# A change to a kernel

A Trainium2 kernel in raw Bass. Each change is traced through the code before it is run; then its result is given, and at the end why.

## The inputs

From the reference program:

~~~python
kernel_name = 'mk_flamingo_gated_d2_seqx_r8_4a60b0'
~~~

The reference program's inputs, by name, type and shape:

~~~text
x: float32 [32, 56, 256]
ctx_1024: float32 [32, 1500, 128]
mask_BxS2_bf1: bool [32, 1500]
g_xattn: float32 [2]
g_ffn: float32 [2]
L0_xattn_Wq: float32 [256, 256]
L0_xattn_bq: float32 [256]
L0_xattn_Wk: float32 [128, 256]
L0_xattn_bk: float32 [256]
L0_xattn_Wv: float32 [128, 256]
L0_xattn_bv: float32 [256]
L0_xattn_Wkv_dca: float32 [128, 512]
L0_xattn_bkv_dca: float32 [512]
L0_xattn_qn_w: float32 [16]
L0_xattn_qn_b: float32 [16]
L0_xattn_kn_w: float32 [16]
L0_xattn_kn_b: float32 [16]
L0_xattn_kn_dca_w: float32 [16]
L0_xattn_kn_dca_b: float32 [16]
L0_xattn_Wo: float32 [256, 256]
L0_xattn_bo: float32 [256]
L0_ffn_w_gate: float32 [704, 256]
L0_ffn_w_up: float32 [704, 256]
L0_ffn_w_down: float32 [256, 704]
L0_ffn_up_reorder_index: int32 [256]
L0_ffn_down_reorder_index: int32 [704]
L1_xattn_Wq: float32 [256, 2048]
L1_xattn_Wk: float32 [128, 1024]
L1_xattn_Wv: float32 [128, 1024]
L1_xattn_Wo: float32 [2048, 256]
L1_ffn_w_gate: float32 [256, 8]
L1_ffn_w1: float32 [8, 256, 1024]
L1_ffn_w2: float32 [8, 1024, 256]
~~~

## The kernel

This version passes the check below. Parts that the changes do not touch are left out, as marked.

~~~python
from contextlib import ExitStack
import concourse.bass as bass
from concourse import mybir
from concourse.alu_op_type import AluOpType as ALU
ACT = mybir.ActivationFunctionType
AX = mybir.AxisListType
F32 = mybir.dt.float32
BF16 = mybir.dt.bfloat16
F16 = mybir.dt.float16
U32 = mybir.dt.uint32
I32 = mybir.dt.int32
U8 = mybir.dt.uint8
# ... lines 13 to 20 left out
BANK = 512
# ... lines 22 to 27 left out
HD0 = 16
DCA = 16
# ... lines 30 to 32 left out
SPAN0 = 4 * CH0
STEP0 = (MAIN - SPAN0) // 2
DUP0 = SPAN0 - STEP0
SCALE0 = HD0 ** -0.5
HPAIRS = HEADS // 2
PARTS = 3 * 2 * HD0
VW = HD0 + 1
PW = 2 * VW
# ... lines 41 to 56 left out
        self.start, at = {}, {"n": 0, **{r: 0 for r in free}}
        for part in ("pro", "first", "mid", "last", "epi"):
# ... lines 59 to 94 left out
class Chain:
    def __init__(self, eng, sem):
        self.eng, self.sem, self.n = eng, sem, 0
    def mark(self, ins):
        ins.then_inc(self.sem, 1)
        self.n += 1
        return self.n
    def settle(self):
        self.eng.wait_ge(self.sem, self.n)
class Kit:
# ... lines 105 to 113 left out
    def bank(self, n, rows, cols, at=0):
        lo = n * BANK + at
        return self.psum[rows[0]:rows[1], lo:lo + cols]
    def banks(self, n, count, rows, cols):
        return self.psum[rows[0]:rows[1], n * BANK:(n + count) * BANK].rearrange(
            "p (b c) -> p b c", c=BANK)[:, :, 0:cols]
def make_persistent(k):
    k.psum = k.keep.enter_context(k.nc.psum_tensor("psum", [P, 8 * BANK], F32))
# ... lines 122 to 144 left out
    with ExitStack() as s:
# ... lines 146 to 149 left out
        with ExitStack() as s0:
            k.values_a = k.sbuf(s0, "values_a", [CH0, CHUNKS, HPAIRS * PW])
            k.rows_raw = k.sbuf(s0, "rows_raw", [CH0, CHUNKS, DC])
            k.sums_t = k.sbuf(s0, "sums_t", [P, HALF])
            k.sums_dt = k.sbuf(s0, "sums_dt", [P, HALF])
    k.sbuf(k.keep, "norm_area", [P, NT * D + DK * TOK])
class Turner:
# ... lines 157 to 179 left out
    def copy_scalar(self, a):
        k = self.k
        for g in range(NT // 4):
            a.wait_ge(self.turned, self.base + g + 1)
            a.activation(k.normed_t[:, 0, g * 4 * TT:(g + 1) * 4 * TT], self._group(g, 0),
                         ACT.Identity).then_inc(self.copied_a, 1)
# ... lines 186 to 194 left out
class Norm(Turner):
# ... lines 196 to 206 left out
    def vector(self, v, chain):
# ... lines 208 to 210 left out
        chain.settle()
        for t in range(NT):
            chain.mark(v.bn_aggr(k.moments[:, t, :], k.bn[:, t, :]))
        chain.settle()
# ... lines 215 to 218 left out
        chain.settle()
        chain.mark(v.tensor_tensor(k.newton2[:, :], k.newton[:, :], k.rough[:, :], ALU.mult))
        chain.settle()
        chain.mark(v.tensor_scalar(k.newton[:, :], k.newton2[:, :], -0.5, 1.5, ALU.mult, ALU.add))
        chain.settle()
        chain.mark(v.tensor_tensor(k.rstd[:, :], k.newton[:, :], k.rough[:, :], ALU.mult))
        chain.settle()
        for t in range(NT):
            v.tensor_scalar(k.normed[:, t, :], k.resid[:, t, :], k.moments[:, t, 0:1],
                            k.rstd[:, t:t + 1], ALU.subtract, ALU.mult).then_inc(self.tile, 1)
# ... lines 229 to 234 left out
def layer0_memory(k, s):
# ... lines 236 to 244 left out
    k.col_parity = sb("col_parity", [TT, 2])
    k.rep16 = sb("rep16", [HD0, P])
    k.small16 = sb("small16", [HD0, 6])
    k.lnwb = sb("lnwb", [P, 6])
    k.bias_in = sb("bias_in", [P, 6])
    k.bias_c = sb("bias_c", [P, 6])
    k.bv_in = sb("bv_in", [P, 4])
    k.bv_sum = sb("bv_sum", [P, 2])
    k.bo_row = sb("bo_row", [1, D])
    k.bo_b = sb("bo_b", [TT, D])
    k.q_stack = sb("q_stack", [PARTS, HPAIRS, TOK], F16)
    k.q_diag = [sb(f"q_diag{i}", [P, HPAIRS, 2, SEQ], F16) for i in range(2)]
    k.key_stack = [sb(f"key_stack{i}", [P, HPAIRS, 3, BANK], F16) for i in range(2)]
    k.key_hi = sb("key_hi", [P, 2, 3, BANK], F16)
    k.key_lo = sb("key_lo", [P, 2, 3, BANK], F16)
    with ExitStack() as tmp:
        k.wq = k.sbuf(tmp, "wq", [P, DK, D])
        k.wo0 = k.sbuf(tmp, "wo0", [P, DK, D])
        k.bv_cols = k.sbuf(tmp, "bv_cols", [P, 2, TT])
        k.q_all = k.sbuf(tmp, "q_all", [P, 2, TOK])
        k.q_hi = k.sbuf(tmp, "q_hi", [P, 2, TOK], F16)
        k.q_lo = k.sbuf(tmp, "q_lo", [P, 2, TOK], F16)
        k.qtmp, k.qsq, k.qlog, k.qrs, k.qhat = (k.sbuf(tmp, name, [P, 2, 4 * TT]) for name in (
            "qtmp", "qsq", "qlog", "qrs", "qhat"))
    k.values = [k.values_a, sb("values_b", [CH0, CHUNKS, HPAIRS * PW])]
    k.kc = sb("kc", [P, 2, 3, BANK])
    k.ksq = sb("ksq", [P, 3, BANK])
    k.krs = sb("krs", [P, 3, BANK])
    k.values_d = [sb(f"values_d{i}", [DCA, HPAIRS * PW]) for i in range(2)]
    k.rows_d = sb("rows_d", [DCA, DC])
    k.ctx_t = sb("ctx_t", [DC, 3, BANK])
    k.maxima = sb("maxima", [TT, HPAIRS, 4])
    k.shift_col = sb("shift_col", [TT, 2, HPAIRS], BF16)
    k.probs_d = sb("probs_d", [DCA, 2, HALF])
    k.rsum, k.rpar, k.rsum_d, k.rpar_d = (sb(n, [TT, HPAIRS, 2]) for n in ("rsum", "rpar", "rsum_d", "rpar_d"))
    k.parts, k.parts_d = (sb(n, [TT, HPAIRS, 2, HD0]) for n in ("parts", "parts_d"))
    k.att_d, k.att_half, k.att = (sb(n, [TT, HPAIRS, HD0]) for n in ("att_d", "att_half", "att"))
    k.att_t = sb("att_t", [P, 2, 2, SEQ])
    k.ytmp = sb("ytmp", [TT, D])
def setup(k):
    nc, i = k.nc, k.i
    norm = k.norm.start()
    (ld_x, ld_small, ld_w, consts, pool_own, w_ready, pe_small, small_ready, q_full, q_cen, q_log,
     q_rstd, q_var, q_hat, q_done, vec, gates_rd, stacked, act_own, q_read) = k.sems(
        "ld_x", "ld_small", "ld_w", "consts", "pool_own", "w_ready", "pe_small", "small_ready",
        "q_full", "q_cen", "q_log", "q_rstd", "q_var", "q_hat", "q_done", "vec", "gates_rd",
        "stacked", "act_own", "q_read")
    k.vec = vec
    N_SMALL = 6 + 3 + 2 + 1 + 4
    GROUP = 4 * TT
    with nc.Block() as block:
        @block.sync
        def _(sp):
            x_tiles = i["x"].rearrange("(t b) s d -> (b s) t d", b=2)
            sp.dma_start(k.resid[:, 0:8, :], x_tiles[:, 0:8, :]).then_inc(ld_x, 16)
            sp.dma_start(k.resid[:, 8:16, :], x_tiles[:, 8:16, :]).then_inc(ld_x, 16)
            sp.dma_start(k.wq[:, :, :], i["L0_xattn_Wq"].rearrange("(c p) n -> p c n", p=P)).then_inc(ld_w, 16)
            sp.dma_start(k.wk[:, :], i["L0_xattn_Wk"]).then_inc(ld_w, 16)
            sp.dma_start(k.wkv_d[:, :], i["L0_xattn_Wkv_dca"]).then_inc(ld_w, 16)
            sp.dma_start(k.wv[:, :], i["L0_xattn_Wv"]).then_inc(ld_w, 16)
            sp.dma_start(k.wo0[:, :, :], i["L0_xattn_Wo"].rearrange("(c p) n -> p c n", p=P)).then_inc(ld_w, 16)
# ... lines 306 to 313 stand in the diff
                                     src[32 * p:32 * p + 32, h, :]).then_inc(stacked, 16)
            sp.wait_ge(stacked, 16 * 3 * HPAIRS)
        @block.gpsimd
        def _(g):
            g.memset(k.ident[:, :], 0.0).then_inc(pool_own, 1)
            g.memset(k.same_head[:, :], 1.0 / HD0).then_inc(pool_own, 1)
            g.memset(k.row_parity3[:, :, :], 1.0).then_inc(pool_own, 1)
            g.memset(k.col_parity[:, :], 1.0).then_inc(pool_own, 1)
            g.memset(k.rep16[:, :], 0.0).then_inc(pool_own, 1)
            g.wait_ge(pool_own, 5)
            g.affine_select(out=k.ident[:, :], in_=k.ident[:, :], compare_op=ALU.not_equal, fill=1.0,
                            base=0, pattern=[[-1, P]], channel_multiplier=1).then_inc(pool_own, 1)
            heads = k.same_head[:, :].rearrange("p (e d) -> p e d", d=HD0)
            blocks = ((heads, HD0, [[-HD0, 8], [0, HD0]]), (k.row_parity3[:, :, :], HD0, [[-2 * HD0, 3], [-HD0, 2]]),
                      (k.col_parity[:, :], SEQ, [[-SEQ, 2]]))
            for ap, _height, first in blocks:
                g.affine_select(out=ap, in_=ap, compare_op=ALU.is_ge, fill=0.0, base=0, pattern=first,
                                channel_multiplier=1).then_inc(pool_own, 1)
            rep = k.rep16[:, :].rearrange("p (e d) -> p e d", d=HD0)
            g.affine_select(out=rep, in_=rep, compare_op=ALU.not_equal, fill=1.0, base=0,
                            pattern=[[0, 8], [-1, HD0]], channel_multiplier=1).then_inc(pool_own, 1)
            g.wait_ge(pool_own, 10)
            for ap, height, first in blocks:
                g.affine_select(out=ap, in_=ap, compare_op=ALU.is_ge, fill=0.0, base=height - 1,
                                pattern=[[-step, n] for step, n in first], channel_multiplier=-1
                                ).then_inc(pool_own, 1)
            g.tensor_copy(k.ident_bf[:, :], k.ident[:, :]).then_inc(pool_own, 1)
            g.memset(k.ones_row[:, :], 1.0).then_inc(pool_own, 1)
            g.memset(k.eps_ln[:, :], LN_EPS).then_inc(pool_own, 1)
            g.memset(k.eps_qk[:, :], QK_EPS).then_inc(pool_own, 1)
            g.wait_ge(pool_own, 17)
            for n, name in enumerate(("qn_w", "qn_b", "kn_w", "kn_b", "kn_dca_w", "kn_dca_b")):
                g.dma_start(k.small16[:, n:n + 1],
                            i["L0_xattn_" + name].rearrange("(d o) -> d o", o=1)).then_inc(ld_small, 16)
            rows = lambda v: v.rearrange("(c p) -> p c", p=P)
            g.dma_start(k.bias_in[:, 0:2], rows(i["L0_xattn_bq"]), allow_slow_non_contiguous=True).then_inc(ld_small, 16)
            g.dma_start(k.bias_in[:, 2:4], rows(i["L0_xattn_bk"]), allow_slow_non_contiguous=True).then_inc(ld_small, 16)
            g.dma_start(k.bias_in[:, 4:6], rows(i["L0_xattn_bkv_dca"][0:D]), allow_slow_non_contiguous=True).then_inc(ld_small, 16)
            g.dma_start(k.bv_in[:, 0:2], rows(i["L0_xattn_bv"]), allow_slow_non_contiguous=True).then_inc(ld_small, 16)
            g.dma_start(k.bv_in[:, 2:4], rows(i["L0_xattn_bkv_dca"][D:2 * D]), allow_slow_non_contiguous=True).then_inc(ld_small, 16)
            g.dma_start(k.bo_row[:, :], i["L0_xattn_bo"].rearrange("(o d) -> o d", o=1)).then_inc(ld_small, 16)
            g.dma_start(k.gates_raw[:, 0:2], i["g_xattn"].rearrange("(o d) -> o d", o=1)).then_inc(ld_small, 16)
            g.dma_start(k.gates_raw[:, 2:4], i["g_ffn"].rearrange("(o d) -> o d", o=1)).then_inc(ld_small, 16)
            for n in range(2):
                tail = k.key_stack[n][PARTS:P, :, :, :]
                g.memset(tail, 0.0).then_inc(consts, 1)
                g.memset(k.q_diag[n][PARTS:P, :, :, :], 0.0).then_inc(consts, 1)
                g.wait_ge(consts, 2 + 5 * n)
                g.memset(k.key_stack[n][PARTS:PARTS + 2, :, 2, SPAN0:BANK], 1.0).then_inc(consts, 1)
                g.wait_ge(consts, 3 + 5 * n)
                g.memset(k.key_stack[n][PARTS:PARTS + 1, :, 2, SPAN0:BANK], 0.0).then_inc(consts, 1)
                g.memset(k.key_stack[n][PARTS:PARTS + 1, :, :, 0:SPAN0], 1.0).then_inc(consts, 1)
            g.wait_ge(consts, 10)
        @block.vector
        def _(v):
            chain = Chain(v, vec)
            v.wait_ge(ld_w, 16 * (5 + HPAIRS))
            groups = ((k.wq[:, 0, :], 0), (k.wq[:, 1, :], 1), (k.wk[:, :], 2), (k.wkv_d[:, 0:D], 3))
            for w, n in groups:
                chain.mark(v.tensor_reduce(k.wmean[:, n, :], w.rearrange("p (h d) -> p h d", d=HD0),
                                           AX.X, ALU.add))
            chain.settle()
            chain.mark(v.tensor_scalar(k.wmean[:, :, :], k.wmean[:, :, :], 1.0 / HD0, None, ALU.mult))
            chain.settle()
            for w, n in groups:
                w3 = w.rearrange("p (h d) -> p h d", d=HD0)
                v.tensor_tensor(w3, w3, k.wmean[:, n, :].unsqueeze(2).to_broadcast([P, HEADS, HD0]),
                                ALU.subtract).then_inc(w_ready, 1)
            v.wait_ge(pool_own, 17)
            chain.mark(v.tensor_tensor(k.row_parity[:, :], k.row_parity3[:, 0, :], k.row_parity3[:, 1, :], ALU.add))
            chain.settle()
            chain.mark(v.tensor_tensor(k.row_parity[:, :], k.row_parity[:, :], k.row_parity3[:, 2, :], ALU.add))
            v.wait_ge(ld_small, 16 * 14)
            chain.mark(v.tensor_tensor(k.bv_sum[:, :], k.bv_in[:, 0:2], k.bv_in[:, 2:4], ALU.add))
            chain.settle()
            v.tensor_copy(k.bv_cols[:, :, :], k.bv_sum[:, :].unsqueeze(2).to_broadcast([P, 2, TT])
                          ).then_inc(small_ready, 1)
            v.wait_ge(ld_x, 32)
            norm.vector(v, chain)
            v.wait_ge(ld_small, 16 * 14)
            v.wait_ge(pe_small, 1)
            v.tensor_copy(k.lnwb[:, :], k.bank(4, (0, P), 6)).then_inc(small_ready, 1)
            v.tensor_tensor(k.bias_c[:, :], k.bias_in[:, :], k.bank(4, (0, P), 6, 8), ALU.subtract
                            ).then_inc(small_ready, 1)
            v.tensor_copy(k.bo_b[:, :], k.bank(5, (0, TT), D)).then_inc(small_ready, 1)
# ... lines 399 to 405 stand in the diff
                                ALU.mult).then_inc(q_hat, 1)
# ... lines 407 to 417 stand in the diff
            pe.wait_ge(ld_small, 16 * 14)
            pe.wait_ge(gates_rd, 1)
            pe.matmul(k.bank(4, (0, P), 6), k.rep16[:, :], k.small16[:, :], start=True, stop=True)
            pe.matmul(k.bank(4, (0, P), 6, 8), k.same_head[:, :], k.bias_in[:, :], start=True, stop=True)
            pe.matmul(k.bank(4, (0, P), 4, 16), k.ones_row[:, :], k.gates_th[:, :], start=True, stop=True)
            pe.wait_ge(ld_w, 16 * (5 + HPAIRS))
            pe.wait_ge(small_ready, 1)
            for h in range(2):
                pe.matmul(k.bank(5, (0, TT), D), k.bv_cols[:, h, :], k.wo0[:, h, :], start=(h == 0), stop=False)
            pe.matmul(k.bank(5, (0, TT), D), k.ones_row[:, 0:TT], k.bo_row[:, :], start=False,
                      stop=True).then_inc(pe_small, 1)
            norm.tensor(pe)
            norm.wait_all(pe)
# ... lines 431 to 437 stand in the diff
                    for c in range(DK):
                        last = pe.matmul(q, k.wq[:, c, h * P:(h + 1) * P],
                                         k.normed_t[:, c, g * GROUP:(g + 1) * GROUP],
                                         start=(c == 0), stop=(c == DK - 1))
                    last.then_inc(q_full, 1)
                if n >= 1:
                    m = n - 1
                    pe.wait_ge(q_cen, m + 1)
                    if m >= 2:
                        pe.wait_ge(q_log, m - 1)
                    pe.matmul(k.bank(2 + m % 2, (0, P), GROUP), k.same_head[:, :], k.qsq[:, m % 2, :],
                              start=True, stop=True).then_inc(q_var, 1)
        @block.scalar
# ... lines 451 to 471 stand in the diff
                    a.wait_ge(q_var, m + 1)
                    a.activation(k.qlog[:, m % 2, :], k.bank(2 + m % 2, (0, P), GROUP), ACT.Ln,
                                 bias=k.eps_qk[:, 0:1]).then_inc(q_log, 1)
                    a.wait_ge(q_log, m + 1)
                    if m >= 2:
                        a.wait_ge(q_hat, m - 1)
                    a.activation(k.qrs[:, m % 2, :], k.qlog[:, m % 2, :], ACT.Exp, scale=-0.5
                                 ).then_inc(q_rstd, 1)
PREP0 = ["T", "K0", "V0", "K1", "V1", "W0", "W1", "WD"] + [f"M{m}" for m in range(HPAIRS)] + ["R"]
SLOTS0 = {0: (["SD"], ["T"]), 1: (["PD"], ["K0"]), 2: (["OT"], ["V0"]), 3: (["ODT"], ["K1"]),
          4: (["C"], ["V1"]), 5: (["Y"], ["W0"]), 6: (["W1"], ["WD"]), 7: (["M0"], ["M1"]),
          8: (["M2"], ["M3"]), 9: (["M4"], ["M5"]), 10: (["M6"], ["M7"]), 11: (["R"], [])}
def runs0(part, odd, unit):
    if unit == "Y" and odd:
        return False
    if part == "first" and not odd and unit in ("OT", "C", "Y"):
        return False
    return not (part == "last" and odd and unit in PREP0)
def pieces0(unit):
    if unit in ("PD", "OT", "ODT", "Y"):
        return 1, "v"
    if unit in ("C", "WD"):
        return 1, "a"
    if unit in ("SD", "R"):
        return 2, "a" if unit == "SD" else "v"
    return 3, "v" if unit[0] == "M" else "a"
def expand0(units):
    return [((odd, u, n), pieces0(u)[1]) for odd, u in units for n in range(pieces0(u)[0])]
def order0(part):
    return expand0([(odd, u) for odd in range(2) for j in range(CHUNKS) for side in SLOTS0[j] for u in side
                    if runs0(part, odd, u)])
def pair_loop(eng, body):
    body("first", 0)
    with eng.Fori(1, PAIRS - 1) as pair:
        body("mid", pair)
    body("last", PAIRS - 1)
def layer0_attention(k):
    nc, i = k.nc, k.i
    (full, free_a, free_v, s_full, shift_done, exp_done, pv_done, rstd, khat, keys_fin, hi_done, lo_done, q_ready, dup_rows, row_ready,
     o_read, rs_own, rsd_own, att_ready, resid_done, loaded, consts) = k.sems(*("a0_" + n for n in (
         "shared_full", "shared_free_a", "shared_free_v", "scores_full", "shift_done", "exp_done", "pv_done", "rstd", "khat", "keys_fin", "hi_done",
         "lo_done", "q_ready", "dup_rows", "row_ready", "o_read", "rs_own", "rsd_own", "att_ready", "resid_done",
         "loaded", "consts")))
    ring = Ring(full, {"a": free_a, "v": free_v}, pro=expand0([(1, u) for u in PREP0]), first=order0("first"),
                mid=order0("mid"), last=order0("last"), epi=expand0([(0, u) for u in ("OT", "C", "Y")]))
    stacked = k.sems("a0_stacked0", "a0_stacked1")
    LOADS = 4
    STACKS = 12
    CONSTS = 8
    S, O, SHARED = 0, 4, 5
    def spans(b):
        return [(0, SPAN0, 0)] + ([(SPAN0, BANK, 1)] if b == 2 else [])
    def scores_bank(j, rows):
        return k.banks(S + 2 * (j % 2), 2, rows, HALF)
    def chunk_cols(j):
        return j // 4, (j % 4) * CH0
    def pair_block(bank, m):
        at = 64 * (m % 2)
        return k.bank(bank, (at, at + PW), TT, (m // 2) * TT)
    with nc.Block() as block:
        @block.sync
        def _(sp):
            def load(batch):
                for b in range(3):
                    sp.dma_start(
                        k.rows_raw[:, 4 * b:4 * b + 4, :],
                        i["ctx"][bass.ds(batch, 1), b * STEP0:b * STEP0 + SPAN0, :].rearrange(
# ... lines 539 to 569 left out
        def _(pe):
            def weighted(bank, values, probs, n, start, stop):
                flat = probs[0:n, :, :].rearrange("p h c -> p (h c)")
                for m in range(HPAIRS):
                    last = pe.matmul(pair_block(bank, m), values[:, m * PW:(m + 1) * PW],
# ... lines 575 to 583 left out
            def piece(part, pair, key, batch):
# ... lines 585 to 588 left out
                if name == "T":
# ... lines 590 to 593 left out
                    if b == 2:
                        last = pe.transpose(k.bank(at, (0, P), DCA, SPAN0), k.rows_d[:, :],
# ... lines 596 to 602 left out
                elif name[0] == "V":
                    last = pe.matmul(k.bank(at, (0, P), BANK), k.same_head[:, :], k.ksq[:, b, :],
                                     start=True, stop=True)
                elif name == "WD":
                    last = pe.matmul(k.bank(at, (0, DCA), D), k.ctx_t[:, 2, SPAN0:BANK],
# ... lines 608 to 625 left out
                elif name == "SD":
                    last = scored(k.bank(at, (0, DCA), HALF), b, odd, 2, slice(SPAN0, BANK))
                elif name == "PD":
                    pe.wait_ge(free_a, ring.was_read(part, pair, (odd, "SD", 1)))
                    last = weighted(at, k.values_d[odd], k.probs_d, DCA, True, True)
                elif name in ("OT", "ODT"):
                    src = k.sums_t if name == "OT" else k.sums_dt
# ... lines 633 to 636 left out
                    for n in range(HPAIRS // 2):
                        last = pe.transpose(k.bank(at, (0, TT), PSPAN, n * P), src[0:PSPAN, n * TT:(n + 1) * TT],
# ... lines 639 to 656 left out
            def scores(part, batch, odd, j):
# ... lines 658 to 662 left out
                for half in range(2):
                    last = scored(scores_bank(j, (0, CH0))[:, half, :], half, odd, b, slice(c, c + CH0))
                last.then_inc(s_full, 1)
            def values(batch, odd, j):
# ... lines 667 to 670 left out
                weighted(O, k.values[odd][:, j, :], k.probs[j % 2], CH0, j == 0, j == CHUNKS - 1
                         ).then_inc(pv_done, 1)
            def body(part, pair):
                for odd in range(2):
                    batch = 2 * pair + odd
                    for j in range(CHUNKS):
# ... lines 677 to 681 left out
                        if j > 0:
                            values(batch, odd, j - 1)
                        elif not (part == "first" and odd == 0):
                            values(batch - 1, 1 - odd, CHUNKS - 1)
# ... lines 686 to 692 left out
            values(BATCH - 1, 1, CHUNKS - 1)
            for name in ("OT", "C", "Y"):
                unit("epi", PAIRS, 0, name, BATCH)
        def read_values(copy, name, b, nxt, at):
            if name == "WD":
                dst, src = k.values_d[nxt][:, :], k.bank(at, (0, DCA), D)
                return copy(dst.rearrange("p (h s) -> p h s", s=VW)[:, :, 0:HD0],
                            src.rearrange("p (h d) -> p h d", d=HD0))
            j = 6 * int(name[1]) + 2 * b
            dst, src = k.values[nxt][:, j:j + 2, :], k.bank(at, (0, CH0), 2 * D)
            return copy(dst.rearrange("p j (h s) -> p (j h) s", s=VW)[:, :, 0:HD0],
                        src.rearrange("p (g d) -> p g d", d=HD0))
        @block.scalar
        def _(a):
            def unit(part, pair, odd, name, batch):
                for b in range(pieces0(name)[0]):
# ... lines 709 to 711 left out
                    if name == "T":
                        n = spans(b)[-1][1]
                        last = a.activation(k.ctx_t[:, b, 0:n], k.bank(at, (0, P), n), ACT.Identity)
                    elif name[0] == "K":
                        h = int(name[1])
                        for dst, f in ((k.kc[:, h, b, :], ACT.Identity), (k.ksq[:, b, :], ACT.Square)):
                            for lo, hi, dca in spans(b):
                                c = (4 if dca else 2) + h
                                last = a.activation(dst[:, lo:hi], k.bank(at, (0, P), hi - lo, lo), f,
                                                    bias=k.bias_c[:, c:c + 1])
                    elif name[0] == "V":
                        if b == 0:
                            at_least(a, khat, 2 * (batch + 1) + int(name[1]))
                        last = a.activation(k.krs[:, b, :], k.bank(at, (0, P), BANK), ACT.Ln,
                                            bias=k.eps_qk[:, 0:1])
                    elif name[0] == "W":
                        last = read_values(lambda o, s: a.activation(o, s, ACT.Identity), name, b, 1 - odd, at)
                    elif name == "SD":
                        last = a.activation(k.probs_d[:, b, :], k.bank(at, (0, DCA), HALF), ACT.Exp, scale=SCALE0)
                    elif name == "C":
                        last = a.activation(k.att_t[:, :, 1 - odd, :],
                                            k.bank(at, (0, P), TT).rearrange("p (e q) -> p e q", q=SEQ),
                                            ACT.Identity)
# ... lines 735 to 752 left out
            a.preload_act_table_set("natural_log_exp_and_others")
# ... lines 754 to 760 left out
        def _(v):
# ... lines 762 to 765 left out
            def read_sums(batch):
                v.wait_ge(pv_done, CHUNKS * batch + CHUNKS)
                copy_sums(k.sums_t, O).then_inc(o_read, 1)
            def divided(at, read, count, own, rsum, rpar, parts):
                tiles = k.bank(at, (0, TT), BANK).rearrange("p (m c) -> p m c", c=64)[:, :, 0:PW].rearrange(
                    "p m (e s) -> p m e s", s=VW)
                v.reciprocal(rsum[:, :, :], tiles[:, :, :, HD0]).then_inc(own, 1)
# ... lines 773 to 777 left out
                v.tensor_tensor(parts[:, :, :, :], tiles[:, :, :, 0:HD0],
                                rpar[:, :, :].unsqueeze(3).to_broadcast([TT, HPAIRS, 2, HD0]), ALU.mult
                                ).then_inc(free_v, 1)
                v.wait_ge(free_v, read)
            def normalise_keys(nb, h):
                v.wait_ge(rstd, 2 * nb + h + 1)
                v.tensor_tensor(k.kc[:, h, :, :], k.kc[:, h, :, :], k.krs[:, :, :], ALU.mult
                                ).then_inc(khat, 1)
                v.wait_ge(khat, 2 * nb + h + 1)
                v.tensor_scalar(k.kc[:, h, :, 0:SPAN0], k.kc[:, h, :, 0:SPAN0],
                                k.lnwb[:, 2:3], k.lnwb[:, 3:4], ALU.mult, ALU.add)
                v.tensor_scalar(k.kc[:, h, 2, SPAN0:BANK], k.kc[:, h, 2, SPAN0:BANK],
                                k.lnwb[:, 4:5], k.lnwb[:, 5:6], ALU.mult, ALU.add).then_inc(keys_fin, 1)
                v.wait_ge(keys_fin, 2 * nb + h + 1)
                v.tensor_copy(k.key_hi[:, h, :, :], k.kc[:, h, :, :]).then_inc(hi_done, 1)
                v.wait_ge(hi_done, 2 * nb + h + 1)
                v.tensor_tensor(k.key_lo[:, h, :, :], k.kc[:, h, :, :], k.key_hi[:, h, :, :], ALU.subtract
                                ).then_inc(lo_done, 1)
            def unit(part, pair, odd, name, batch):
                for b in range(pieces0(name)[0]):
                    piece(part, pair, odd, name, b, batch)
                if name == f"M{HPAIRS - 1}":
                    v.wait_ge(free_v, ring.was_read(part, pair, (odd, name, 2)))
                    v.tensor_reduce(k.shift_col[:, 0, :], k.maxima[:, :, 0:3], AX.X, ALU.max, negate=True)
                    v.tensor_reduce(k.shift_col[:, 1, :], k.maxima[:, :, 3:4], AX.X, ALU.max, negate=True
                                    ).then_inc(shift_done, 1)
                elif name == "R":
                    v.wait_ge(free_v, ring.was_read(part, pair, (odd, "R", 1))).then_inc(row_ready, 1)
            def piece(part, pair, odd, name, b, batch):
                key = (odd, name, b)
                at, read = SHARED + ring.bank(part, key), ring.was_read(part, pair, key)
                ring.wait_full(v, part, pair, key)
                if name == "PD":
                    last = copy_sums(k.sums_dt, at)
                elif name == "ODT":
                    divided(at, read, batch, rsd_own, k.rsum_d, k.rpar_d, k.parts_d)
                    v.tensor_tensor(k.att_d[:, :, :], k.parts_d[:, :, 0, :], k.parts_d[:, :, 1, :], ALU.add
                                    ).then_inc(rsd_own, 1)
                    return
                elif name == "OT":
                    prev = batch - 1
                    at_least(v, att_ready, prev)
                    divided(at, read, prev, rs_own, k.rsum, k.rpar, k.parts)
                    v.wait_ge(rsd_own, 3 * prev + 3)
                    v.tensor_tensor(k.att_half[:, :, :], k.parts[:, :, 0, :], k.att_d[:, :, :], ALU.add
                                    ).then_inc(rs_own, 1)
                    v.wait_ge(rs_own, 3 * prev + 3)
                    v.tensor_tensor(k.att[:, :, :], k.parts[:, :, 1, :], k.att_half[:, :, :], ALU.add
                                    ).then_inc(att_ready, 1)
                    return
                elif name[0] == "M":
                    m = int(name[1])
                    for lo, hi, dca in spans(b):
                        c = 3 if dca else b
                        last = v.tensor_reduce(k.maxima[:, m, c:c + 1], k.bank(at, (0, TT), hi - lo, lo),
                                               AX.X, ALU.max)
                elif name == "R":
                    last = v.tensor_copy(
                        k.q_diag[1 - odd][PARTS:PARTS + 2, 4 * b:4 * b + 4, :, :].rearrange(
                            "p m e q -> p (m e q)"), k.bank(at, (PARTS, PARTS + 2), HALF))
                elif name == "Y":
                    v.tensor_tensor(k.ytmp[:, :], k.bank(at, (0, TT), D), k.bo_b[:, :], ALU.add
                                    ).then_inc(free_v, 1)
                    v.wait_ge(free_v, read)
                    row = k.resid[:, bass.ds(pair - 1, 1), :].rearrange("p o d -> p (o d)")
                    v.scalar_tensor_tensor(out=row, in0=k.ytmp[:, :], scalar=k.gates[0:TT, 0:1],
                                           in1=row, op0=ALU.mult, op1=ALU.add).then_inc(resid_done, 1)
                    return
                last.then_inc(free_v, 1)
            def body(part, pair):
                for odd in range(2):
                    batch = 2 * pair + odd
                    if not (part == "first" and odd == 0):
                        read_sums(batch - 1)
                    for j in range(CHUNKS):
                        for side in SLOTS0[j]:
                            for name in side:
                                if pieces0(name)[1] == "v":
                                    if runs0(part, odd, name):
                                        unit(part, pair, odd, name, batch)
                        if not (part == "last" and odd):
                            if j in (3, 5):
                                normalise_keys(batch + 1, (j - 3) // 2)
            v.wait_ge(consts, CONSTS)
            for h in range(2):
                normalise_keys(0, h)
            for name in PREP0:
                if pieces0(name)[1] == "v":
                    unit("pro", 0, 1, name, -1)
            pair_loop(v, body)
            read_sums(BATCH - 1)
            for name in ("OT", "Y"):
                unit("epi", PAIRS, 0, name, BATCH)
# ... lines 871 to 883 stand in the diff
            def prepare(nb, nxt, used, values_read):
                if not (isinstance(nb, int) and nb == 0):
                    g.wait_ge(s_full, used + 1)
                g.tensor_tensor(
                    k.q_diag[nxt][0:PARTS, :, :, :],
                    k.q_stack[:, :, bass.ds(nb * SEQ, SEQ)].unsqueeze(2).to_broadcast([PARTS, HPAIRS, 2, SEQ]),
                    k.row_parity[:, :].unsqueeze(1).unsqueeze(3).to_broadcast([PARTS, HPAIRS, 2, SEQ]),
                    ALU.mult).then_inc(q_ready, 1)
                for count in values_read:
                    wait_alone(k, g, free_a, count)
                g.memset(k.values[nxt][0:DUP0, 4:12:4, :], 0.0).then_inc(dup_rows, 1)
            def body(part, pair):
                for odd in range(2):
                    batch = 2 * pair + odd
                    if not (part == "last" and odd):
                        prepare(batch + 1, 1 - odd, CHUNKS * batch, values_read(part, pair, odd))
            prepare(0, 0, 0, values_read("pro", 0, 1))
            pair_loop(g, body)
INNER = 704
IC = 6
ITAIL = INNER - 5 * P
IPAD = IC * P
IHALF = INNER // 2
FP8_MAX = 448.0
EXP_BITS = 0x7F800000
FP8_LEAST = 2.0 ** -6
FP8_MAGIC = 1.5 * 2.0 ** 20
def ffn_memory(k, s):
    sb = lambda name, shape, dt=F32: k.sbuf(s, name, shape, dt)
    k.up_row_i = sb("up_row_i", [1, D], I32)
    k.down_row_i = sb("down_row_i", [1, INNER], I32)
    k.up_row = sb("up_row", [1, D])
    k.down_row = sb("down_row", [1, INNER])
    k.down_col = sb("down_col", [P, IC], I32)
    k.ones = sb("ones", [P, P])
    k.feature_i = sb("feature_i", [P, IC], I32)
    k.feature = sb("feature", [P, IC])
    k.up_count = sb("up_count", [P, DK])
    k.down_count = sb("down_count", [P, IC])
    k.diag = sb("diag", [P, 2, P])
    k.count_b = sb("count_b", [P, D])
    k.up_mask = sb("up_mask", [P, D])
    k.down_mask = sb("down_mask", [P, IPAD])
    k.amax_w = sb("amax_w", [P, 2 * IC + DK])
    k.inv_w = sb("inv_w", [P, 2 * IC + DK])
    k.gate_scale = sb("gate_scale", [TT, IPAD])
    k.up_scale = sb("up_scale", [TT, IPAD])
    k.down_scale = sb("down_scale", [TT, D])
    k.qg_t = sb("qg_t", [P, DK, INNER], BF16)
    k.qu_t = sb("qu_t", [P, DK, INNER], BF16)
    k.qd_t = sb("qd_t", [P, IC, D], BF16)
    k.amax_x = sb("amax_x", [TT, NT])
    k.inv_x = sb("inv_x", [TT, NT])
    k.scale_x = sb("scale_x", [TT, NT])
    k.amax_t = sb("amax_t", [TT, NT])
    k.inv_t = sb("inv_t", [TT, NT])
    k.scale_t = sb("scale_t", [TT, NT])
    k.qx_t = sb("qx_t", [P, DK, TOK], BF16)
    with ExitStack() as prep:
        k.wg = sb2(k, prep, "wg", [P, IC, D])
# ... lines 944 to 961 left out
def round_fp8(v, chain, value, magic, out):
    chain.mark(v.tensor_scalar(magic.bitcast(U32), value.bitcast(U32), EXP_BITS, None, ALU.bitwise_and))
    chain.settle()
    chain.mark(v.tensor_scalar(magic, magic, FP8_LEAST, FP8_MAGIC, ALU.max, ALU.mult))
    chain.settle()
    chain.mark(v.tensor_tensor(value, value, magic, ALU.add))
    chain.settle()
    return v.tensor_tensor(out, value, magic, ALU.subtract)
def ffn_prepare(k):
# ... lines 971 to 978 left out
    with nc.Block() as block:
# ... lines 980 to 1007 left out
        def _(pe):
# ... lines 1009 to 1024 left out
            for src, outer, inner in ((k.qg, IC, DK), (k.qu, IC, DK), (k.qd, DK, IC)):
                pe.wait_ge(wq_done, (k.qg, k.qu, k.qd).index(src) + 1)
                for c in range(inner):
                    if n >= 2:
                        pe.wait_ge(turned_read, n - 1)
                    for o in range(outer):
                        rows = chunk(o) if outer == IC else P
                        last = pe.transpose(turn_bank(k, n)[:, o * P:o * P + rows],
                                            src[0:rows, o, c * P:(c + 1) * P], k.ident_bf[0:rows, 0:rows])
# ... lines 1034 to 1046 left out
        def _(a):
# ... lines 1048 to 1050 left out
            for q in range(NT // 4):
                for c in range(DK):
                    a.wait_ge(turned, n + 1)
                    a.activation(k.qx_t[:, c, q * 4 * TT:(q + 1) * 4 * TT], turn_bank(k, n)[:, 0:4 * TT],
                                 ACT.Identity).then_inc(tok_read, 1)
                    n += 1
        @block.vector
        def _(v):
# ... lines 1059 to 1066 left out
            for size, pieces, count in ((D, DK, k.up_count), (INNER, IC, k.down_count)):
                if size == D:
                    src = k.bank(0, (0, P), D)
                    chain.mark(v.tensor_copy(k.idx_b[:, 0:D], src))
# ... lines 1071 to 1074 left out
                chain.settle()
                for c in range(pieces):
                    chain.mark(v.tensor_scalar(k.equal[:, 0:size], k.idx_b[:, 0:size],
                                               k.feature[:, c:c + 1], None, ALU.is_equal))
                    chain.settle()
                    chain.mark(v.tensor_reduce(count[:, c:c + 1], k.equal[:, 0:size], AX.X, ALU.add))
                    chain.settle()
            n = 0
            def spread_column(name, column, pieces, dst, rows):
# ... lines 1084 to 1093 left out
                chain.settle()
            spread_column("up_count", k.up_count, DK, k.up_mask, P)
            chain.mark(v.tensor_scalar(k.up_mask[:, :], k.up_mask[:, :], 1.0, None, ALU.min))
            chain.settle()
            spread_column("down_count", k.down_count, IC, k.down_mask, P)
            chain.mark(v.tensor_scalar(k.down_mask[:, :], k.down_mask[:, :], 1.0, None, ALU.min))
            chain.settle()
            v.wait_ge(gathered, 16 * 2 * IC)
            v.wait_ge(ld_w, 16)
            for m, (w, q, mask, pieces, size, at) in enumerate((
# ... lines 1104 to 1109 left out
                chain.settle()
                chain.mark(v.tensor_reduce(k.amax_w[:, at:at + pieces], tmp, AX.X, ALU.max,
                                           apply_absolute_value=True))
                chain.settle()
# ... lines 1114 to 1116 left out
                chain.settle()
# ... lines 1118 to 1120 left out
                chain.settle()
# ... lines 1122 to 1140 left out
            for q in range(NT // 4):
                ts = slice(4 * q, 4 * q + 4)
                mb = k.up_mask[0:TT, :].unsqueeze(1).to_broadcast([TT, 4, D])
                chain.mark(v.tensor_tensor(k.xm[:, ts, :], k.normed[:, ts, :], mb, ALU.mult))
                chain.settle()
                chain.mark(v.tensor_reduce(k.amax_x[:, ts], k.xm[:, ts, :], AX.X, ALU.max,
                                           apply_absolute_value=True))
                chain.settle()
                chain.mark(v.reciprocal(k.inv_x[:, ts], k.amax_x[:, ts]))
                chain.mark(v.tensor_scalar(k.scale_x[:, ts], k.amax_x[:, ts], 1.0 / FP8_MAX, None, ALU.mult))
                chain.settle()
# ... lines 1152 to 1154 left out
                chain.settle()
# ... lines 1156 to 1163 left out
def turn_bank(k, n):
    return k.bank(n % 2 + 6, (0, P), BANK).bitcast(BF16)
def ffn_run(k):
    nc = k.nc
    (g_full, u_full, g_read, u_read, silu_done, hid_done, amax_done, scaled, rounding, rounded, turned,
     turned_read, y_full, y_read, resid_done, vec, consts) = k.sems(*("f1_" + n for n in (
         "g_full", "u_full", "g_read", "u_read", "silu_done", "hid_done", "amax_done", "scaled", "rounding",
         "rounded", "turned", "turned_read", "y_full", "y_read", "resid_done", "vec", "consts")))
# ... lines 1172 to 1178 left out
    def turned_bank(par):
        return k.bank(4 + par, (0, P), BANK).bitcast(BF16)
    with nc.Block() as block:
# ... lines 1182 to 1208 left out
        def _(v):
# ... lines 1210 to 1213 left out
            with v.Fori(0, NT) as t:
                for which, src, dst, full, read in ((0, k.gate_scale, k.gate, g_full, g_read),
                                                    (1, k.up_scale, k.hidden, u_full, u_read)):
                    v.wait_ge(full, t + 1)
                    v.scalar_tensor_tensor(out=halves(tile(dst, t)), in0=gu_banks(which),
                                           scalar=k.scale_x[:, bass.ds(t, 1)], in1=halves(src[:, 0:INNER]),
                                           op0=ALU.mult, op1=ALU.mult).then_inc(read, 1)
            chain = Chain(v, vec)
            for q in range(NT // 4):
                ts = slice(4 * q, 4 * q + 4)
# ... lines 1224 to 1226 left out
                chain.settle()
                chain.mark(v.reciprocal(k.inv_t[:, ts], k.amax_t[:, ts]))
                chain.mark(v.tensor_scalar(k.scale_t[:, ts], k.amax_t[:, ts], 1.0 / FP8_MAX, None, ALU.mult))
                chain.settle()
# ... lines 1231 to 1235 left out
                chain.settle()
                chain.mark(v.tensor_scalar(magic, magic, FP8_LEAST, FP8_MAGIC, ALU.max, ALU.mult))
                chain.settle()
# ... lines 1239 to 1251 left out
        def _(a):
# ... lines 1253 to 1257 left out
            for t in range(NT):
                if t % 4 == 0:
                    a.wait_ge(amax_done, t // 4 + 1)
                a.activation(k.hidden[:, t, :], k.hidden[:, t, :], ACT.Identity,
                             scale=k.inv_t[:, t:t + 1]).then_inc(scaled, 1)
            with a.Fori(0, HALVES) as u:
                for par in range(2):
# ... lines 1265 to 1267 left out
                    a.activation(k.qh_t[:, par, :, :].rearrange("p c n -> p (c n)"),
                                 turned_bank(par)[:, 0:IC * TT], ACT.Identity).then_inc(turned_read, 1)
        @block.gpsimd
        def _(g):
# ... lines 1272 to 1278 left out
            with g.Fori(0, NT // 4) as q:
                g.wait_ge(rounding, q + 1)
                for n in range(4):
                    t = 4 * q + n
                    g.wait_ge(turned_read, t + 1)
                    g.tensor_tensor(k.q_hidden[:, n % 2, 0:INNER], tile(k.hidden, t), tile(k.gate, t),
                                    ALU.subtract).then_inc(rounded, 1)
# ... lines 1286 to 1341 left out
def layer1_prepare(k):
# ... lines 1343 to 1346 left out
    (ld_w, ld_m, consts, own_p, kv_turned, kv_read, q_turned, q_read, w_full, w_read, mask_v, any_full,
     q_full, stage_a, stage_v, vec, own_a) = k.sems(*("p1_" + n for n in (
         "ld_w", "ld_m", "consts", "own_p", "kv_turned", "kv_read", "q_turned", "q_read", "w_full", "w_read",
# ... lines 1350 to 1352 left out
    with nc.Block() as block:
# ... lines 1354 to 1384 left out
        def _(pe):
# ... lines 1386 to 1391 left out
            for h in range(HEADS + 1):
                if h < HEADS:
                    if h >= 2:
                        pe.wait_ge(q_read, h - 1)
# ... lines 1396 to 1399 left out
                if h >= 1:
                    m = h - 1
                    pe.wait_ge(q_read, m + 1)
# ... lines 1403 to 1427 left out
        def staged(n):
            g, h = divmod(n, HEADS)
# ... lines 1430 to 1432 left out
        def _(a):
            for m in range(HEADS):
                a.wait_ge(w_full, m + 1)
                a.activation(k.qk_w[:, :, m, :], k.bank(4 + m % 2, (0, P), D).rearrange("p (c n) -> p c n", n=P),
                             ACT.Identity).then_inc(own_a, 1)
                a.activation(k.vo_w[:, m, :], k.bank(4 + m % 2, (0, P), D, D), ACT.Identity).then_inc(w_read, 1)
            norm.scalar(a)
            norm.copy_scalar(a)
            for n in range(GROUPS * HEADS):
# ... lines 1442 to 1445 left out
                a.activation(hi, q, ACT.Identity).then_inc(stage_a, 1)
        @block.vector
        def _(v):
# ... lines 1449 to 1453 left out
            for h in range(HEADS):
# ... lines 1455 to 1457 left out
                v.tensor_copy(k.wq1_t[:, h % 2, :], k.bank(2 + h % 2, (0, P), D)).then_inc(q_read, 1)
            v.wait_ge(ld_m, 32)
            chain.mark(v.tensor_copy(k.mask_row[:, :], k.mask_row8[:, :]))
            chain.settle()
            chain.mark(v.tensor_reduce(k.any_col[:, :], k.mask_row[:, :], AX.X, ALU.max))
            chain.settle()
# ... lines 1464 to 1469 left out
            for n in range(GROUPS * HEADS):
                v.wait_ge(stage_a, n + 1)
                hi, lo, q = staged(n)
                v.tensor_tensor(lo, q, hi, ALU.subtract).then_inc(stage_v, 1)
def layer1_attention(k):
# ... lines 1475 to 1477 left out
     resid_done, consts) = k.sems(*("a1_" + n for n in (
         "shared_full", "shared_free", "row_ready", "scores_full", "exp_done", "pv_done", "bc_ready", "hi_ready",
         "o_read", "rs_own", "max_own", "resid_done", "consts")))
    loaded = k.sems("a1_loaded0", "a1_loaded1")
    q_loaded = k.sems("a1_q_loaded0", "a1_q_loaded1")
    S, O, SHARED = 0, 2, 5
# ... lines 1484 to 1487 left out
    with nc.Block() as block:
        @block.sync
        def _(sp):
# ... lines 1491 to 1494 left out
            def load_q(par, batch):
                for q, src in ((k.q1_hi, k.q1_dram[0]), (k.q1_lo, k.q1_dram[1])):
                    sp.dma_start(q[par][:, :], src[:, bass.ds(batch, 1), :].rearrange("p o n -> p (o n)")
# ... lines 1498 to 1513 left out
        def _(pe):
# ... lines 1515 to 1561 left out
            def values(batch, odd, j):
# ... lines 1563 to 1566 left out
                dst = k.banks(O, 3, (0, P), BANK)
# ... lines 1568 to 1573 left out
            def body(part, pair):
                for odd in range(2):
                    batch = 2 * pair + odd
                    for j in range(CHUNKS):
# ... lines 1578 to 1582 left out
                        if j > 0:
                            values(batch, odd, j - 1)
                        elif not (part == "first" and odd == 0):
                            values(batch - 1, 1 - odd, CHUNKS - 1)
# ... lines 1587 to 1593 left out
            values(BATCH - 1, 1, CHUNKS - 1)
# ... lines 1595 to 1597 left out
        def _(a):
            def unit(part, pair, odd, name, number, batch):
                a.wait_ge(full, number + 1)
                if name == "T":
                    a.activation(k.ctx_hi[1 - odd][:, :, :], shared(3, (0, P), SPAN1), ACT.Identity
                                 ).then_inc(hi_ready, 1)
                    return
                elif name == "B":
                    last = a.activation(k.bias_row[:, :, :], shared(3, (0, P), SPAN1), ACT.Identity)
                elif name == "OT":
                    last = a.activation(k.heads_t[:, :, 1 - odd, :],
                                        k.bank(SHARED, (0, P), HQ).rearrange("p (h q) -> p h q", q=SEQ),
                                        ACT.Identity)
                elif name == "R":
                    a.activation(k.row1[1 - odd][:, :], k.bank(SHARED, (0, 1), HQ), ACT.Identity, scale=-1.0
# ... lines 1613 to 1616 left out
            def body(part, pair):
                for odd in range(2):
                    batch = 2 * pair + odd
                    for j in range(CHUNKS):
# ... lines 1621 to 1624 left out
                        bias = k.mask_bias[:, bass.ds(batch, 1), j]
                        a.activation(k.probs[j % 2][0:CH1, :, :], k.banks(S, 2, (0, CH1), HALF), ACT.Exp,
                                     bias=bias, scale=SCALE1).then_inc(exp_done, 1)
# ... lines 1628 to 1635 left out
        def _(v):
            def read_sums(batch):
                v.wait_ge(pv_done, CHUNKS * batch + CHUNKS)
                src = k.banks(O, 3, (0, P), BANK)
                tiles = src[:, :, 0:3 * (DC + 1)].rearrange("p b (t c) -> p b t c", c=DC + 1)
# ... lines 1641 to 1656 left out
            def unit(part, pair, odd, name, number, batch):
                if name == "T":
                    v.wait_ge(hi_ready, batch + 2)
                    v.tensor_tensor(k.ctx_lo[1 - odd][:, :, :], shared(3, (0, P), SPAN1),
                                    k.ctx_hi[1 - odd][:, :, :], ALU.subtract).then_inc(free, 1)
# ... lines 1662 to 1722 left out
    k.earlier = sb("earlier", [TT, TT], BF16)
# ... lines 1724 to 1742 left out
def moe_route(k):
# ... lines 1744 to 1752 left out
    with nc.Block() as block:
# ... lines 1754 to 1805 left out
        def _(v):
# ... lines 1807 to 1809 left out
            def step(ins):
                chain.mark(ins)
                chain.settle()
# ... lines 1813 to 1824 left out
            v.tensor_tensor(k.logits[:, :, :], k.logits[:, :, :], each(k.m_max), ALU.subtract
# ... lines 1826 to 1845 left out
            chain.mark(v.tensor_tensor(k.m_diff[:, :], k.m_slot[:, :], k.spill[:, :], ALU.subtract))
# ... lines 1847 to 1997 left out
def lay_out(inputs):
    import numpy as np
    a = {n: np.asarray(inputs[n]) for n in _INS}
    for kind in ("W", "b"):
        both = np.concatenate([a[f"L0_xattn_{kind}k"], a[f"L0_xattn_{kind}v"]], axis=-1)
        both = both.reshape(both.shape[:-1] + (HEADS, 2, HD0))
# ... lines 2004 to 2025 left out
~~~

## The check

Each version is built for the chip and then run in the instruction-level simulator with its race detector on. The run must end, and the outputs must be finite and agree with the reference within bounds. A version can fail by a data race, a semaphore race, a deadlock, NaN or inf, wrong values, a read of memory that it has not written, or a refusal by the build. The simulator fills memory that was never written with NaN and refuses most reads of bytes that still belong to an earlier tile. The race detector takes semaphore waits and drains, with what follows from them, as order. Queue order serves between TensorE's matmuls and transposes, except in the row-tile case below; on another engine it does not order a compute instruction's write after an earlier compute instruction's read, whatever the distance. It also counts as data races, when nothing orders them, two engines on one PSUM bank and 32-partition quadrant, reads included; two matmuls from different row tiles of one tiling mode into one bank and quadrant; and two Pool instructions in which different Q7 cores both read or both write the same 16 partitions, the cores being counted from each operand's start partition. A wait on an engine's compute instruction covers its earlier compute instructions. Most reads of SBUF or PSUM bytes last written under another tensor's name are refused, padding included.

## Change 1, to the kernel above

~~~diff
--- before.py
+++ after.py
@@ -306,8 +306,8 @@
             for m in range(HPAIRS):
                 sp.dma_start(k.wo_par[HD0 * m:HD0 * (m + 1), :, :], i["L0_xattn_Wo"][
                     2 * HD0 * m:2 * HD0 * (m + 1), :].rearrange("(e d) n -> d e n", d=HD0)).then_inc(ld_w, 16)
-            sp.wait_ge(q_read, 1)
             for h in range(2):
+                sp.wait_ge(q_read, 4 * (h + 1))
                 for p in range(4):
                     for part, src in enumerate((k.q_hi, k.q_hi, k.q_lo)):
                         sp.dma_start(k.q_stack[32 * part:32 * part + 32, 4 * h + p, :],
@@ -399,7 +399,7 @@
             v.tensor_copy(k.gates[:, :], k.bank(4, (0, P), 4, 16)).then_inc(small_ready, 1)
             norm.copy_vector(v)
             for n in range(8):
-                g, h = divmod(n, 2)
+                h, g = divmod(n, 4)
                 v.wait_ge(q_rstd, n + 1)
                 v.wait_ge(small_ready, 5)
                 v.tensor_tensor(k.qhat[:, n % 2, :], k.qtmp[:, n % 2, :], k.qrs[:, n % 2, :],
@@ -407,11 +407,12 @@
                 v.wait_ge(q_hat, n + 1)
                 v.tensor_scalar(k.q_all[:, h, g * GROUP:(g + 1) * GROUP], k.qhat[:, n % 2, :],
                                 k.lnwb[:, 0:1], k.lnwb[:, 1:2], ALU.mult, ALU.add).then_inc(q_done, 1)
-            v.wait_ge(q_done, 8)
+                v.wait_ge(q_done, n + 1)
+                part = (slice(None), h, slice(g * GROUP, (g + 1) * GROUP))
+                chain.mark(v.tensor_copy(k.q_hi[part], k.q_all[part]))
+                chain.settle()
+                v.tensor_tensor(k.q_lo[part], k.q_all[part], k.q_hi[part], ALU.subtract).then_inc(q_read, 1)
             v.wait_ge(w_ready, 4)
-            chain.mark(v.tensor_copy(k.q_hi[:, :, :], k.q_all[:, :, :]))
-            chain.settle()
-            v.tensor_tensor(k.q_lo[:, :, :], k.q_all[:, :, :], k.q_hi[:, :, :], ALU.subtract).then_inc(q_read, 1)
         @block.tensor
         def _(pe):
             pe.wait_ge(pool_own, 17)
@@ -431,7 +432,7 @@
             pe.wait_ge(w_ready, 4)
             for n in range(9):
                 if n < 8:
-                    g, h = divmod(n, 2)
+                    h, g = divmod(n, 4)
                     q = k.bank(n % 2, (0, P), GROUP)
                     if n >= 2:
                         pe.wait_ge(q_cen, n - 1)
@@ -451,21 +452,22 @@
         def _(a):
             a.wait_ge(ld_small, 16 * 14)
             a.activation(k.gates_th[:, :], k.gates_raw[:, :], ACT.Tanh).then_inc(gates_rd, 1)
+            a.preload_act_table_set("natural_log_exp_and_others")
             norm.scalar(a)
             norm.copy_scalar(a)
             a.wait_ge(small_ready, 5)
             a.wait_ge(pool_own, 17)
             for n in range(9):
                 if n < 8:
-                    h = n % 2
+                    h, buf = n // 4, n % 2
                     a.wait_ge(q_full, n + 1)
                     if n >= 2:
                         a.wait_ge(q_hat, n - 1)
                         a.wait_ge(q_var, n - 1)
                     src = k.bank(n % 2, (0, P), GROUP)
-                    a.activation(k.qtmp[:, h, :], src, ACT.Identity, bias=k.bias_c[:, h:h + 1]
+                    a.activation(k.qtmp[:, buf, :], src, ACT.Identity, bias=k.bias_c[:, h:h + 1]
                                  ).then_inc(act_own, 1)
-                    a.activation(k.qsq[:, h, :], src, ACT.Square, bias=k.bias_c[:, h:h + 1]
+                    a.activation(k.qsq[:, buf, :], src, ACT.Square, bias=k.bias_c[:, h:h + 1]
                                  ).then_inc(q_cen, 1)
                 if n >= 1:
                     m = n - 1
@@ -871,13 +873,15 @@
             v.wait_ge(resid_done, PAIRS)
         @block.gpsimd
         def _(g):
-            g.memset(k.kc[:, :, :, :], 0.0).then_inc(consts, 1)
-            g.memset(k.ksq[:, :, :], 0.0).then_inc(consts, 1)
-            g.memset(k.sums_t[:, :], 0.0).then_inc(consts, 1)
-            g.memset(k.sums_dt[:, :], 0.0).then_inc(consts, 1)
+            g.memset(k.kc[:, :, 0:2, SPAN0:BANK], 0.0).then_inc(consts, 1)
+            g.memset(k.ksq[:, 0:2, SPAN0:BANK], 0.0).then_inc(consts, 1)
+            g.memset(k.sums_t[32:64, :], 0.0).then_inc(consts, 1)
+            g.memset(k.sums_dt[32:64, :], 0.0).then_inc(consts, 1)
             for n in range(2):
-                g.memset(k.values[n][:, :, :], 1.0).then_inc(consts, 1)
-                g.memset(k.values_d[n][:, :], 1.0).then_inc(consts, 1)
+                g.memset(k.values[n][:, :, :].rearrange("p j (h s) -> p (j h) s", s=VW)[:, :, HD0:VW], 1.0
+                         ).then_inc(consts, 1)
+                g.memset(k.values_d[n][:, :].rearrange("p (h s) -> p h s", s=VW)[:, :, HD0:VW], 1.0
+                         ).then_inc(consts, 1)
             g.wait_ge(consts, CONSTS)
             def values_read(part, pair, odd):
                 return [ring.was_read(part, pair, (odd, *key)) for key in (("W0", 2), ("WD", 0), ("W1", 2))]
~~~

### Trace

1. The hunks, in order.
- a. SP: `sp.wait_ge(q_read, 1)` becomes `sp.wait_ge(q_read, 4 * (h + 1))` inside the h loop, before the `q_stack` DMAs from `q_hi`, `q_lo`.
- b. Vector: `h, g = divmod(n, 4)`; indices of `q_all`.
- c. Vector: the hi/lo split moves into the n loop, per part; semaphores `q_done`, `vec`, `q_read`.
- d. TensorE: the same `divmod`; banks 0/1, `wq`, `normed_t`.
- e. ScalarE: a table preload after the Tanh; `buf = n % 2` for `qtmp`, `qsq`, and `h = n // 4` for `bias_c`.
- f. Pool in `layer0_attention`: the memsets of `kc`, `ksq`, `sums_t`, `sums_dt`, `values[n]`, `values_d[n]` shrink; semaphore `consts`.

2. Index agreement (b, d, e). n=0 gives h=0, g=0, buffer 0. n=3 gives h=0, g=3, buffer 1. n=4 gives h=1, g=0, buffer 0. n=7 gives h=1, g=3, buffer 1. TensorE uses `wq[:, c, h*P:(h+1)*P]` and group g into bank n % 2. ScalarE reads bank n % 2 with bias column n // 4, the same h. Vector reads `qtmp[:, n % 2, :]`, which equals `buf`. Buffer waits (`q_cen`, `q_hat`, `q_var`, `q_log`) count by n and buffers still alternate by n, so reuse is guarded as before. All eight (h, g) pairs are covered once.

3. The split (c). Is `q_all[part]` read before it is written? `v.wait_ge(q_done, n + 1)` follows the increment on the `tensor_scalar`; values 1 to 8. The copy is followed by `chain.settle()` before the subtract reads `q_hi[part]`. Parts are disjoint across trips. `qhat[:, n % 2]` is rewritten at n+2 after the `q_done` wait of trip n, which covers its reader. The dropped `wait_ge(q_done, 8)` returns as the wait at n=7. The dtypes are those of the old whole-tensor ops.

4. SP counts (a). `q_read` rises by one per trip, to 8. The wait for 4 is met by trips 0 to 3, all of h=0; the wait for 8 by all trips. Only VectorE increments it, from a FIFO queue. The h=0 DMAs read `src[..., h, :]` with h=0 while Vector writes h=1, disjoint columns. No engine waits on SP's `q_stack` DMAs here except through block end; SP ends on `stacked` at 16·3·8 = 384, matching 24 DMAs. No cycle arises.

5. Preload (e). Its neighbours are the Tanh before it and `norm.scalar(a)` after it, whose body is left out. The set holds exp and ln, used later in this block. The Trainium skill, "ScalarE: Activation LUTs", states that a function missing from the active set gives wrong values silently, and that the back end places a load before each activation that needs one. Whether `norm.scalar` uses another set is not printed.

6. `consts` count (f): 4 + 2·2 = 8 = CONSTS, unchanged.

7. `kc` and `ksq`. ScalarE writes `dst[:, lo:hi]` per `spans(b)`: `0:SPAN0` for every b, and `SPAN0:BANK` for b=2. The unwritten part is b=0,1 at `SPAN0:BANK`, exactly what the new memsets cover. Readers are the V matmul on `ksq[:, b, :]` and `normalise_keys` on `kc[:, h, :, :]`. In that region `krs` is exp(-0.5·ln(eps)) if the left-out line is the Exp, finite, times 0. The full memset also gave these tensors a writer before ScalarE; now ScalarE and Pool write disjoint bytes. Covered.

8. `values` and `values_d`. `read_values` writes `[:, :, 0:HD0]` of each VW=17 group. For W0, j = 0, 2, 4 with two chunks each; for W1, j = 6, 8, 10: chunks 0 to 11 on CH0 rows. WD writes all 16 groups on DCA rows. HPAIRS·PW = 8·34 = 272 = 16·17. The memset sets column 16 of each group to 1.0, so data plus ones cover every byte. The `DUP0` memset zeroes rows of chunks 4 and 8 after `values_read`, unchanged. The strided view keeps partitions in dim 0 and steps within the row. `values_a` shares space with "norm_area" by the scoped allocation; the prologue `pro` with odd=1 writes `values[0]` through W0 and W1, and `values_d[0]` through WD, before the first `weighted` read, so every byte read has been written under its own name. The dup memset is a write.

9. `sums_t` and `sums_dt`, the tightest place. `pair_block` puts m at partitions `64 * (m % 2)` to +PW: 0 to 33 and 64 to 97, columns (m // 2)·TT. The transpose reads `src[0:PSPAN, n*TT:(n+1)*TT]`. `divided` views 64-column groups and takes `0:PW`, so PSPAN must reach 64 + 34 = 98 if both groups come from the transpose; its definition is left out. Does the read touch rows nobody writes? `copy_sums` is left out. If it copies the two blocks, rows 0 to 33 and 64 to 97 are written, the gap 34 to 63 lies inside the memset 32:64, and rows up to 97 are covered. Rows 98 to 127 would be stale only with PSPAN above 98, which the printed lines do not show. These two tensors alias "norm_area". A start of 32 with 32 partitions is quadrant aligned.

10. Order of the overlap at rows 32, 33. Vector does `v.wait_ge(consts, CONSTS)` before any `copy_sums`, so the memset precedes the copy. The transpose waits are left out; a wait on Vector's copy inherits the `consts` order.

11. The Pool rule: two Pool instructions in which different cores, counted from each operand's start, both read or write the same 16 partitions. The memsets `sums_t[32:64]` and `sums_dt[32:64]` start at 32, so by that counting cores 0 and 1 write partitions 32 to 63, while the `kc`, `ksq` and `values` memsets start at 0, where cores 2 and 3 write those partitions. No wait stands between them. They touch different tensors, so different bytes. Does the rule need shared bytes? The passing setup block answers from printed lines: `memset(key_stack[n][PARTS:PARTS + 1, ...])` starting at 96 runs unordered only against others starting at 96, and `g.wait_ge(consts, ...)` there guards overlapping bytes. At n=1, `key_stack[1][96:128]` also starts at 96, so no counter-example appears. The Trainium skill, "GPSIMD Engine Reference", describes the hazard as stale bytes read from another core's write, which needs the same bytes. The wording of the check names partitions only, yet a race concerns one memory location, and no byte is shared here. The two `sums` memsets share a start with each other.

12. Weighing. Steps 2 to 4 and 6 to 8 close on printed lines. Step 9 rests on PSPAN and `copy_sums`, with geometry that fits 98 rows. Step 11 is the remaining possible race, without shared bytes. The riskiest new access is the transpose of `src[0:PSPAN, ...]` over the gap rows, closed by the `[32:64, :]` memsets and `v.wait_ge(consts, CONSTS)`. The forecast is a pass.

Verdict before the run: it passes the check (chance of passing: 66 in 100).

### Result

The version failed with a data race.

~~~text
RaceCondition: Serialization hazard (Pool instruction with Q7 core 2 writing SBUF partitions 32-47 then Pool instruction with Q7 core 0 writing SBUF partitions 32-47): the earlier instruction is Pool instruction #48 and engine Pool is only synchronized with Pool instructions through #46 when the current instruction issues; two Q7 cores both reading, or both writing, the same 16 SBUF partitions at the same time can corrupt data and hang the Pool engine (seen on trn2 hardware). Make the Pool engine wait for the earlier instruction's completion before it issues the current one.
Earlier instruction:
I-5408 :  PL Memset out=[dt.float32@ksq_set+496:[[1536, 128], [512, 2], [1, 16]]] mode=Const constant=0  update:S[a0_consts]++1
Current instruction:
I-5409 :  PL Memset out=[dt.float32@sums_t_set+14336:[[448, 32], [1, 448]]] mode=Const constant=0  update:S[a0_consts]++1
~~~

## Trying a fix

Step 11 names this fault: `ksq` (#48, core 2) and `sums_t` (#49, core 0) both write partitions 32-47, synchronized only through #46. Disjoint bytes do not excuse it. The new start 32 needs completion waits before `sums_t` and, for the same clash, before `values[0]`.

~~~diff
--- before.py
+++ after.py
@@ -876,6 +876,8 @@
             g.memset(k.kc[:, :, 0:2, SPAN0:BANK], 0.0).then_inc(consts, 1)
             g.memset(k.ksq[:, 0:2, SPAN0:BANK], 0.0).then_inc(consts, 1)
+            g.wait_ge(consts, 2)
             g.memset(k.sums_t[32:64, :], 0.0).then_inc(consts, 1)
             g.memset(k.sums_dt[32:64, :], 0.0).then_inc(consts, 1)
+            g.wait_ge(consts, 4)
             for n in range(2):
                 g.memset(k.values[n][:, :, :].rearrange("p j (h s) -> p (j h) s", s=VW)[:, :, HD0:VW], 1.0
~~~

The wait for 2 completes `kc` and `ksq` before the memsets that start at 32; the wait for 4 completes those before the ones that start at 0. Both counts come from earlier Pool instructions, so they can be met, and the total stays at `CONSTS`. Later printed Pool work starts at 0. The left-out `PSPAN` and `copy_sums` may still hide an unwritten read, a moderate risk. Chance of passing: 84 in 100.

The patched version passed the check.

The pass confirms that two completion waits cure the core clash, although the patched version was not run on a chip. By the rule both are needed, one on each side of the memsets from partition 32; the message shows only the first clash, and no version with one wait was run. All the narrowed ranges stay and the count stays 8. The patch gives up the overlap of Q7 cores across those two points. The forecast's doubt over `PSPAN` and `copy_sums` concerned left-out lines; the run showed no unwritten read.

## Why change 1 failed

The check's Pool rule decides the case: different Q7 cores, counted from each operand's start partition, must not write the same 16 partitions unordered, whatever the tensors. Before the change `g.memset(k.sums_t[:, :], 0.0)` and its neighbours all started at partition 0, so each partition kept one core. The message says that the hazard can corrupt data and hang Pool on trn2. The Trainium skill, "GPSIMD Engine Reference", agrees that consecutive Pool instructions are no barrier between cores.

The trace in hindsight. Step 11 found the pair and dismissed it: "a race concerns one memory location, and no byte is shared here". It did so although it had just noted that "The wording of the check names partitions only", and the rule as worded was met in full.

The step also recorded that in the setup block "no counter-example appears". That block pointed the other way: its memsets from `PARTS` = 96 follow `g.wait_ge(pool_own, 17)`, which covers every earlier Pool write from partition 0. The skill passage that it cited concerns a read after a write and does not narrow the check's write-write rule.

Step 12 called the transpose over the gap rows the riskiest new access, above a clash that the printed lines already showed. The patched version leaves `[32:64, :]` unchanged and passed, so step 9's doubt was no fault in the simulator.

To carry over. When a change narrows a Pool instruction to a partition range with a new start, count the cores from each operand's start and compare with the Pool instructions not separated from it by a wait. Under this check, two unordered Pool instructions in which different cores both read, or both write, the same 16 partitions are a race even on different tensors.
